# A change to a kernel

A Trainium2 kernel in Tile for eight cores. Each change is traced through the code before it is run; then its result is given, and at the end why.

## The inputs

From the reference program:

~~~python
kernel_name = 'mk_decoder_postln_d1_seqx_r8_79df36'
~~~

The reference program's inputs, by name, type and shape, before any split over the cores:

~~~text
x: bfloat16 [1, 1024, 128]
ctx_1024: bfloat16 [1, 6404, 128]
L0_attn_Wu: bfloat16 [128, 128]
L0_attn_bu: bfloat16 [128]
L0_attn_Wv: bfloat16 [128, 128]
L0_attn_bv: bfloat16 [128]
L0_attn_W1: bfloat16 [64, 64]
L0_attn_b1: bfloat16 [64]
L0_attn_W2: bfloat16 [64, 64]
L0_attn_b2: bfloat16 [64]
L0_attn_W3: bfloat16 [64, 128]
L0_attn_b3: bfloat16 [128]
L0_attn_Wo: bfloat16 [128, 128]
L0_attn_bo: bfloat16 [128]
L0_xattn_ln_l_w: bfloat16 [128]
L0_xattn_ln_l_b: bfloat16 [128]
L0_xattn_ln_c_w: bfloat16 [128]
L0_xattn_ln_c_b: bfloat16 [128]
L0_xattn_Wq: bfloat16 [128, 1024]
L0_xattn_Wkv: bfloat16 [128, 2048]
L0_xattn_Wo: bfloat16 [1024, 128]
L0_xattn_bo: bfloat16 [128]
L0_ffn_Wr: bfloat16 [8, 128]
L0_ffn_We: bfloat16 [8, 128, 128]
~~~

## The kernel

This version passes the check below.

~~~python
import math
import ml_dtypes
import numpy as np
import concourse.bass as bass
import concourse.tile as tile
from concourse import mybir
from concourse.kernels.custom_comms.mesh import tile_mesh_einops_device
BF = mybir.dt.bfloat16
F32 = mybir.dt.float32
ACT = mybir.ActivationFunctionType
ALU = mybir.AluOpType
AX = mybir.AxisListType
ENG = mybir.EngineType
C8 = ("core_a", "core_b", "hbm")
GROUPS = [list(range(8))]
EPS = 1e-5
CAP = 385
E11 = float(np.exp(11.0))
EM11 = float(np.exp(-11.0))
def input_shard_spec():
    return {
        "L0_attn_Wu": (None, C8),
        "L0_attn_bu": (C8,),
        "L0_attn_Wv": (None, C8),
        "L0_attn_bv": (C8,),
        "L0_attn_W3": (None, C8),
        "L0_attn_b3": (C8,),
        "L0_xattn_Wq": (None, C8),
        "L0_xattn_Wo": (C8, None),
    }
def _tables():
    bf = ml_dtypes.bfloat16
    L, E = 1024, 64
    pos = np.arange(L, dtype=np.float64)[:, None]
    div = np.exp(np.arange(0, E, 2, dtype=np.float64) * -(math.log(10000.0) / E))
    pe = np.zeros((L, E))
    pe[:, 0::2] = np.sin(pos * div)
    pe[:, 1::2] = np.cos(pos * div)
    peT = pe.T.astype(np.float32)
    hi = peT.astype(bf)
    lo = (peT - hi.astype(np.float32)).astype(bf)
    pe_hl = np.concatenate([hi, lo], 0)
    th = np.pi * (2 * np.arange(128) + 1) / 256.0
    r = np.arange(128)
    t = np.arange(256)
    fwd = np.concatenate([np.cos(np.outer(r, th)), -np.sin(np.outer(r, th))], 1)
    inv = np.concatenate([np.cos(np.outer(th, t)), -np.sin(np.outer(th, t))], 1) / 128.0
    eye = np.eye(128)
    cen = eye - 1.0 / 128
    up = np.triu(np.ones((128, 128)), 1)
    sel = np.tile(np.eye(16), (8, 1))
    sel2 = np.zeros((128, 12))
    sel2[:24] = np.tile(np.eye(12), (2, 1))
    dec = np.exp(-0.01 * (np.arange(8)[None, :] * 128 + np.arange(128)[:, None])).astype(np.float32)
    dhi = dec.astype(bf)
    dlo = (dec - dhi.astype(np.float32)).astype(bf)
    ca = np.concatenate([eye, fwd, dhi, dlo], 1).astype(np.float32).astype(bf)
    cb = np.concatenate([inv, cen, up, sel, sel2], 1).astype(np.float32).astype(bf)
    return pe_hl, ca, cb
def kernel(tc, ins, outs):
    nc = tc.nc
    out = outs[0]
    pe_np, ca_np, cb_np = _tables()
    pe_d = nc.inline_tensor(pe_np, name="tab_pe")
    ca_d = nc.inline_tensor(ca_np, name="tab_ca")
    cb_d = nc.inline_tensor(cb_np, name="tab_cb")
    pid = nc.partition_id()
    with (
        tc.sbuf_pool(name="const", bufs=1) as cp,
        tc.sbuf_pool(name="work", bufs=1) as wp,
        tc.sbuf_pool(name="ptile", bufs=7) as pp,
        tc.sbuf_pool(name="ep", bufs=2) as ep,
        tc.psum_pool(name="psS", bufs=2) as psS,
        tc.psum_pool(name="psO", bufs=1) as psO,
        tc.psum_pool(name="psM", bufs=2) as psM,
        tc.manual_schedule(engines={ENG.PE, ENG.Activation, ENG.DVE}),
    ):
        def bank():
            return psM.tile([128, 512], F32, name="m", tag="m")
        def bankb():
            return psM.tile([128, 1024], BF, name="mb", tag="m")
        def obank():
            return psO.tile([128, 512], F32, name="oda"), psO.tile([128, 512], F32, name="odb")
        def sbank():
            return psS.tile([128, 2, 512], F32, name="S", tag="S")
        mm = nc.tensor.matmul
        V, A = nc.vector, nc.scalar
        pe = cp.tile([128, 1024], BF, name="pe")
        ca = cp.tile([128, 400], BF, name="ca")
        cb = cp.tile([128, 796], BF, name="cb")
        x_nat = cp.tile([128, 8, 128], BF, name="x_nat")
        cx = cp.tile([128, 6, 128], BF, name="cx")
        cxe = cp.tile([128, 2, 128], BF, name="cxe")
        cxt = cp.tile([4, 128], BF, name="cxt")
        w1 = cp.tile([128, 64], BF, name="w1")
        w2 = cp.tile([128, 64], BF, name="w2")
        w3 = cp.tile([128, 16], BF, name="w3")
        b12 = cp.tile([128, 2], BF, name="b12")
        wuv = cp.tile([128, 32], BF, name="wuv")
        row = cp.tile([1, 48], BF, name="row")
        colsb = cp.tile([128, 6], BF, name="colsb")
        dec = cp.tile([128, 8], F32, name="dec")
        wo1 = cp.tile([128, 128], BF, name="wo1")
        wq = cp.tile([128, 128], BF, name="wq")
        wkv = cp.tile([128, 2, 1024], BF, name="wkv")
        wkvo = cp.tile([128, 2, 128], BF, name="wkvo")
        wo2 = cp.tile([128, 128], BF, name="wo2")
        wr_n = cp.tile([8, 128], BF, name="wr_n")
        we = cp.tile([128, 8, 128], BF, name="we")
        ctx = ins["ctx_1024"][0]
        def rowload(eng, a, n, name):
            eng.dma_start(row[0:1, a : a + n], ins[name][:].unsqueeze(0))
        def colload(eng, dst, name):
            eng.dma_start(dst, ins[name][:].unsqueeze(1))
        def dup(eng, dst, name, n):
            src = ins[name][:, :] if n > 1 else ins[name][:].unsqueeze(1)
            eng.dma_start(dst, src.unsqueeze(0).to_broadcast([2, 64, n]))
        nc.sync.dma_start(pe[:], pe_d[:, :])
        dup(nc.scalar, w1[:], "L0_attn_W1", 64)
        dup(nc.scalar, b12[:, 0:1], "L0_attn_b1", 1)
        nc.sync.dma_start(x_nat[:], ins["x"][0].rearrange("(p a) d -> p a d", a=8))
        nc.sync.dma_start(ca[:], ca_d[:, :])
        dup(nc.sync, w2[:], "L0_attn_W2", 64)
        dup(nc.sync, b12[:, 1:2], "L0_attn_b2", 1)
        nc.sync.dma_start(wuv[:, 0:16], ins["L0_attn_Wu"][:, :])
        nc.sync.dma_start(wuv[:, 16:32], ins["L0_attn_Wv"][:, :])
        nc.sync.dma_start(cx[:], ctx[bass.ds(pid * 768, 768), :].rearrange("(p j) d -> p j d", j=6))
        wkv_v = ins["L0_xattn_Wkv"][:, :].rearrange("d (g n) -> d g n", g=2)
        dup(nc.gpsimd, w3[:], "L0_attn_W3", 16)
        rowload(nc.gpsimd, 0, 16, "L0_attn_bu")
        rowload(nc.gpsimd, 16, 16, "L0_attn_bv")
        rowload(nc.gpsimd, 32, 16, "L0_attn_b3")
        colload(nc.sync, colsb[:, 3:4], "L0_xattn_ln_c_w")
        colload(nc.sync, colsb[:, 4:5], "L0_xattn_ln_c_b")
        nc.sync.dma_start(wkv[:], wkv_v)
        nc.sync.dma_start(cb[:], cb_d[:, :])
        nc.sync.dma_start(wo1[:], ins["L0_attn_Wo"][:, :])
        nc.sync.dma_start(wq[:], ins["L0_xattn_Wq"][:, :])
        colload(nc.sync, colsb[:, 0:1], "L0_attn_bo")
        colload(nc.sync, colsb[:, 1:2], "L0_xattn_ln_l_w")
        colload(nc.sync, colsb[:, 2:3], "L0_xattn_ln_l_b")
        colload(nc.sync, colsb[:, 5:6], "L0_xattn_bo")
        nc.sync.dma_start(cxe[:], ctx[6144:6400, :].rearrange("(p j) d -> p j d", j=2))
        nc.sync.dma_start(cxt[:], ctx[6400:6404, :])
        nc.sync.dma_start(wkvo[:], wkv_v[:, :, bass.ds(pid * 128, 128)])
        nc.sync.dma_start(wo2[:], ins["L0_xattn_Wo"][:, :])
        nc.sync.dma_start(wr_n[:], ins["L0_ffn_Wr"][:, :])
        ident = ca[:, 0:128]
        fwd = ca[:, 128:384]
        inv = cb[:, 0:512]
        cen = cb[:, 512:640]
        upm = cb[:, 640:768]
        sel = cb[:, 768:784]
        sel2 = cb[0:24, 784:796]
        A.preload_act_table_set("gelu_apprx_tanh_and_others")
        ones = cp.tile([128, 128], BF, name="ones")
        V.memset(ones[:], 1.0)
        w3z = cp.tile([128, 2, 16], BF, name="w3z")
        V.memset(w3z[:], 0.0)
        avg = cp.tile([128, 128], BF, name="avg")
        V.memset(avg[:], 1.0 / 128)
        epsb = cp.tile([128, 2], F32, name="epsb")
        V.memset(epsb[:, 0:1], EPS)
        V.memset(epsb[:, 1:2], EPS * EPS)
        mhalf = cp.tile([128, 16], F32, name="mhalf")
        V.memset(mhalf[:], -0.5)
        econ = cp.tile([128, 2], F32, name="econ")
        V.memset(econ[:], float(np.e))
        kTz = cp.tile([128, 4, 2, 128], BF, name="kTz")
        V.memset(kTz[:], 0.0)
        def prsqrt(o, i, R, n):
            nc.gpsimd.tensor_scalar(o, i, EPS, None, op0=ALU.add)
            nc.gpsimd.tensor_tensor(o, o, mhalf[0:R, 0:n], op=ALU.pow)
        def stats(srcs, mv_):
            R = mv_.shape[0]
            sts = [ep.tile([128, 6], F32, name=f"bst{j}") for j in range(len(srcs))]
            for st, src in zip(sts, srcs):
                V.bn_stats(st[0:R, :], src)
            for j, st in enumerate(sts):
                V.bn_aggr(mv_[:, j, :], st[0:R, :])
        mvs = [wp.tile([128, 2, 2], F32, name=f"mv{h}") for h in range(3)]
        crs = [wp.tile([128, 2], F32, name=f"crs{h}") for h in range(3)]
        cns = [wp.tile([128, 2, 128], BF, name=f"cn{h}") for h in range(3)]
        cTs = [cp.tile([128, 256], BF, name=f"cT{h}") for h in range(3)]
        def cstat(h):
            stats([cx[:, 2 * h + j, :] for j in range(2)], mvs[h])
            prsqrt(crs[h][:], mvs[h][:, :, 1], 128, 2)
        def cnorm(h, eng):
            for j in range(2):
                eng.tensor_scalar(cns[h][:, j, :], cx[:, 2 * h + j, :], mvs[h][:, j, 0:1], crs[h][:, j : j + 1], op0=ALU.subtract, op1=ALU.mult)
        def ctransp(h):
            ps = bankb()
            for j in range(2):
                nc.tensor.transpose(ps[:, j * 128 : j * 128 + 128], cns[h][:, j, :], ident)
            A.activation(cTs[h][:], ps[:, 0:256], ACT.Identity, bias=cols[:, 4:5], scale=cols[:, 3:4])
        kvS = [cp.tile([128, 8, 512], BF, name=f"kvS{h}") for h in range(3)]
        kvR = [cp.tile([128, 8, 512], BF, name=f"kvR{h}") for h in range(3)]
        def kv_unit(h, u, bk, eng):
            if u < 4:
                for g in range(2):
                    c0 = (2 * u + g) * 128
                    mm(bk[:, 256 * g : 256 * g + 256], wkv[:, 0, c0 : c0 + 128], cTs[h][:], start=True, stop=True, skip_group_check=True)
                dst = kvS[h][:, 2 * u : 2 * u + 2, 0:256]
                src = bk.rearrange("p (s c) -> p s c", s=2)
            else:
                j, q = divmod(u - 4, 2)
                mm(bk, cTs[h][:, 128 * j : 128 * j + 128], wkv[:, 1, q * 512 : q * 512 + 512], start=True, stop=True, skip_group_check=True)
                dst = kvS[h][:, 4 * q : 4 * q + 4, 256 + 128 * j : 384 + 128 * j]
                src = bk.rearrange("p (s c) -> p s c", s=4)
            eng(dst, src)
        def kv_send(h):
            tile_mesh_einops_device(tc, kvR[h][:], kvS[h][:], rearrange="R p S f -> S p R f", replica_groups=GROUPS, stream=f"c{h}")
        b12f = cp.tile([128, 2], F32, name="b12f")
        V.tensor_copy(b12f[:, 0:1], b12[:, 0:1])
        sc1 = sbank()
        for hf in range(2):
            hs = slice(64 * hf, 64 * hf + 64)
            mm(sc1[hs, 0, :], w1[:], pe[:, hf * 512 : hf * 512 + 512], start=True, stop=True, skip_group_check=True)
        h1 = wp.tile([128, 512], BF, name="h1")
        A.activation(h1[:], sc1[:, 0, :], ACT.Gelu_apprx_tanh, bias=b12f[:, 0:1])
        xT = cp.tile([128, 1024], BF, name="xT")
        xTv = xT[:].rearrange("d (p a) -> d a p", a=8)
        px = [bankb(), bankb()]
        pxv = [t[:, 0:512].rearrange("d (a p) -> d a p", a=4) for t in px]
        for i in range(4):
            nc.tensor.transpose(pxv[0][:, i, :], x_nat[:, i, :], ident)
        V.tensor_copy(xTv[:, 0:4, :], pxv[0])
        V.tensor_copy(b12f[:, 1:2], b12[:, 1:2])
        for hf in range(2):
            hs = slice(64 * hf, 64 * hf + 64)
            mm(sc1[hs, 1, :], w2[hs, :], h1[hs, :], start=True, stop=True, skip_group_check=True)
        for i in range(4, 8):
            nc.tensor.transpose(pxv[1][:, i - 4, :], x_nat[:, i, :], ident)
        V.tensor_copy(xTv[:, 4:8, :], pxv[1])
        V.tensor_tensor(dec[:], ca[:, 384:392], ca[:, 392:400], op=ALU.add)
        for hf in range(2):
            V.tensor_copy(w3z[64 * hf : 64 * hf + 64, hf, :], w3[64 * hf : 64 * hf + 64, :])
        h2 = wp.tile([128, 512], BF, name="h2")
        A.activation(h2[:], sc1[:, 1, :], ACT.Gelu_apprx_tanh, bias=b12f[:, 1:2])
        A.preload_act_table_set("natural_log_exp_and_others")
        oda, odb = obank()
        pu = oda[:, 0:256].rearrange("p (a c) -> p a c", a=8)
        mm(pu, ones[0:1, :], row[0:1, 0:32].unsqueeze(1).to_broadcast([1, 8, 32]), start=True, stop=False, skip_group_check=True)
        for tb in range(8):
            mm(pu[:, tb, :], xT[:, tb * 128 : tb * 128 + 128], wuv[:], start=False, stop=True, skip_group_check=True)
        vb = wp.tile([128, 8, 16], BF, name="vb")
        V.tensor_copy(vb[:], pu[:, :, 16:32])
        sc2 = sbank()
        ph = sc2[:, 0, 0:128].rearrange("p (a c) -> p a c", a=8)
        mm(ph, ones[0:1, :], row[0:1, 32:48].unsqueeze(1).to_broadcast([1, 8, 16]), start=True, stop=False, skip_group_check=True)
        for tb in range(8):
            mm(ph[:, tb, :], h2[:, (tb % 4) * 128 : (tb % 4) * 128 + 128], w3z[:, tb // 4, :], start=False, stop=True, skip_group_check=True)
        hd = wp.tile([128, 8, 16], BF, name="hd")
        V.tensor_tensor(hd[:], ph, dec[:].unsqueeze(2).to_broadcast([128, 8, 16]), op=ALU.mult)
        def spectrum(bk, src):
            pv = bk.rearrange("p (b a c) -> p b a c", b=2, a=8)
            for ri in range(2):
                mm(pv[:, ri], fwd[:, ri * 128 : ri * 128 + 128], src, start=True, stop=True, skip_group_check=True)
            return pv
        pv = spectrum(odb[:, 0:256], vb[:])
        sc3 = sbank()
        pvh = spectrum(sc3[:, 0, 0:256], hd[:])
        vri = wp.tile([128, 2, 8, 16], BF, name="vri")
        vsw = wp.tile([128, 2, 8, 16], BF, name="vsw")
        hri = wp.tile([128, 2, 8, 16], BF, name="hri")
        V.tensor_copy(vri[:], pv)
        A.copy(hri[:], pvh)
        A.activation(vsw[:, 0], pv[:, 1], ACT.Copy, scale=-1.0)
        A.copy(vsw[:, 1], pv[:, 0])
        ub = wp.tile([128, 8, 16], F32, name="ub")
        A.copy(ub[:], pu[:, :, 0:16])
        cols = cp.tile([128, 6], F32, name="cols")
        A.copy(cols[:, 3:5], colsb[:, 3:5])
        cstat(0)
        py = bank()
        pyv = py[:, 0:256].rearrange("p (b a c) -> p b a c", b=2, a=8)
        AC, VC = A.copy, V.tensor_copy
        kva, kvb_ = sbank(), sbank()
        kbs = [oda[:], odb[:], kva[:, 0, :], kvb_[:, 0, :]]
        for k in range(8):
            for w, src in ((0, vri), (1, vsw)):
                n = 8 - k
                t = wp.tile([128, 2, 8, 16], BF, name=f"t{w}{k}")
                hb = hri[:, w, k, :].unsqueeze(1).unsqueeze(1).to_broadcast([128, 2, n, 16])
                V.tensor_tensor(t[:, :, 0:n, :], src[:, :, 0:n, :], hb, op=ALU.mult)
                mm(pyv[:, :, k:8, :], ident, t[:, :, 0:n, :], start=(k == 0 and w == 0), stop=(k == 7 and w == 1), skip_group_check=True)
            if k == 2:
                cnorm(0, V)
                ctransp(0)
            if k >= 6:
                kv_unit(0, k - 6, kbs[k - 6], AC)
        ys = wp.tile([128, 2, 8, 16], BF, name="ys")
        V.tensor_copy(ys[:], pyv)
        kv_unit(0, 2, kbs[2], AC)
        cstat(1)
        ps = bank()
        pc = ps[:, 0:128].rearrange("p (a c) -> p a c", a=8)
        for ri in range(2):
            mm(pc, inv[:, ri * 256 : ri * 256 + 128], ys[:, ri], start=(ri == 0), stop=False, skip_group_check=True)
        for ri in range(2):
            mm(pc[:, 1:8, :], inv[:, ri * 256 + 128 : ri * 256 + 256], ys[:, ri, 0:7, :], start=False, stop=(ri == 1), skip_group_check=True)
        yb = wp.tile([128, 8, 16], BF, name="yb")
        V.tensor_tensor(yb[:], pc, ub[:], op=ALU.mult)
        kv_unit(0, 3, kbs[3], AC)
        cstat(2)
        ysend = wp.tile([16, 1024], BF, name="ysend")
        pt = bankb()
        for tb in range(8):
            nc.tensor.transpose(pt[0:16, tb * 128 : tb * 128 + 128], yb[:, tb, :], ident)
        V.tensor_copy(ysend[:, 0:512], pt[0:16, 0:512])
        kv_unit(0, 4, kbs[0], AC)
        A.copy(ysend[:, 512:1024], pt[0:16, 512:1024])
        yT = cp.tile([128, 1024], BF, name="yT")
        tile_mesh_einops_device(tc, yT[:], ysend[:], repeat="R c n -> S (R c) n", replica_groups=GROUPS, stream="y")
        for u in range(5, 8):
            kv_unit(0, u, kbs[u % 4], AC)
        kv_send(0)
        cnorm(1, V)
        ctransp(1)
        V.tensor_copy(cols[:, 0:3], colsb[:, 0:3])
        wm = wp.tile([128, 1], F32, name="wm")
        V.tensor_reduce(wm[:], wo1[:], axis=AX.X, op=ALU.add)
        wqf = cp.tile([128, 128], BF, name="wqf")
        V.tensor_scalar(wqf[:], wq[:], cols[:, 1:2], 0.125, op0=ALU.mult, op1=ALU.mult)
        wmn = wp.tile([128, 128], BF, name="wmn")
        V.tensor_scalar(wmn[:], avg[:], wm[:], -1.0, op0=ALU.mult, op1=ALU.mult)
        ps = bank()
        mm(ps[:, 0:1], wq[:], colsb[:, 2:3], start=True, stop=True, skip_group_check=True)
        mm(ps[:, 1:2], cen, colsb[:, 0:1], start=True, stop=True, skip_group_check=True)
        mm(ps[:, 2:3], cen, colsb[:, 5:6], start=True, stop=True, skip_group_check=True)
        bcol = cp.tile([128, 3], F32, name="bcol")
        V.tensor_copy(bcol[:], ps[:, 0:3])
        V.tensor_scalar(bcol[:, 0:1], bcol[:, 0:1], 0.125, None, op0=ALU.mult)
        b_q, b_o1, b_o2 = [bcol[:, i : i + 1] for i in range(3)]
        kv_unit(1, 0, kbs[0], AC)
        kv_unit(1, 1, kbs[1], VC)
        cnorm(2, V)
        ctransp(2)
        for u in range(2, 5):
            kv_unit(1, u, kbs[u % 4], VC if u % 2 else AC)
        x1 = cp.tile([128, 1024], F32, name="x1")
        qT = cp.tile([128, 1024], BF, name="qT")
        def zmm(dst, sl):
            mm(dst, cen, xT[:, sl], start=True, stop=False)
            mm(dst, wo1[:], yT[:, sl], start=False, stop=False)
            mm(dst, wmn[:], yT[:, sl], start=False, stop=True)
        s0 = slice(0, 256)
        pzb, pvb = bank(), bank()
        pz, pvar = pzb[:, 0:256], pvb[:, 0:256]
        zmm(pz, s0)
        sq = ep.tile([128, 256], BF, name="sq1")
        A.activation(sq[:], pz, ACT.Square, bias=b_o1)
        mm(pvar, avg[:], sq[:], start=True, stop=True)
        kv_unit(1, 5, kbs[1], VC)
        l2 = ep.tile([128, 256], F32, name="l2")
        A.activation(l2[:], pvar, ACT.Ln, bias=epsb[:, 1:2], scale=1.0 + EPS)
        A.activation(l2[:], l2[:], ACT.Exp, scale=-0.5)
        lat = ep.tile([128, 256], BF, name="lat")
        V.scalar_tensor_tensor(lat[:], pz, b_o1, l2[:], op0=ALU.add, op1=ALU.mult)
        zt = sbank()
        mm(zt[:, 0, 0:256], wqf[:], lat[:], start=True, stop=True)
        l1 = ep.tile([128, 256], F32, name="l1")
        A.activation(l1[:], pvar, ACT.Ln, bias=epsb[:, 0:1])
        A.activation(l1[:], l1[:], ACT.Exp, scale=-0.5)
        V.tensor_scalar(qT[:, s0], zt[:, 0, 0:256], b_q, None, op0=ALU.add)
        kv_unit(1, 6, oda[:], AC)
        kv_unit(1, 7, odb[:], VC)
        kv_send(1)
        wrT = cp.tile([128, 8], BF, name="wrT")
        vT = cp.tile([128, 128], BF, name="vT")
        Pt = cp.tile([128, 2, 256], BF, name="Pt")
        kE = cp.tile([128, 256], BF, name="kE")
        vE = cp.tile([128, 2, 128], BF, name="vE")
        def bg_kv():
            V.scalar_tensor_tensor(x1[:, s0], pz, b_o1, l1[:], op0=ALU.add, op1=ALU.mult)
            yield 0, 396
            for u in range(8):
                kv_unit(2, u, bank()[:], VC)
                yield (1 if u % 2 else 0), 600
            kv_send(2)
        def bg_first():
            mve = wp.tile([128, 2, 2], F32, name="mve")
            mvt = wp.tile([4, 1, 2], F32, name="mvt")
            stats([cxe[:, j, :] for j in range(2)], mve)
            stats([cxt[:]], mvt)
            rse = wp.tile([128, 2], F32, name="rse")
            prsqrt(rse[:], mve[:, :, 1], 128, 2)
            rst = wp.tile([4, 1], F32, name="rst")
            prsqrt(rst[:], mvt[:, :, 1], 4, 1)
            yield 1, 850
            zs = wp.tile([128, 768], F32, name="zs")
            sqr = wp.tile([128, 768], BF, name="sqr")
            V.memset(we[:, 0, 0:2], 0.0)
            nc.sync.dma_start(we[:], ins["L0_ffn_We"][:, :, :].rearrange("e d f -> d e f"))
            for c in range(3):
                cs = slice(256 * c, 256 * c + 256)
                ps = bank()
                zmm(ps[:, 0:256], slice(256 + 256 * c, 512 + 256 * c))
                V.tensor_scalar(zs[:, cs], ps[:, 0:256], b_o1, None, op0=ALU.add)
                V.tensor_tensor(sqr[:, cs], zs[:, cs], zs[:, cs], op=ALU.mult)
                yield 1, 730
            ps = bank()
            for b in range(6):
                mm(ps[:, b : b + 1], sqr[:, 128 * b : 128 * b + 128], avg[:, 0:1], start=True, stop=True, skip_group_check=True)
            rr = wp.tile([128, 12], F32, name="rr")
            V.tensor_scalar(rr[:, 0:6], ps[:, 0:6], 1.0 + EPS, EPS * EPS, op0=ALU.mult, op1=ALU.add)
            V.tensor_scalar(rr[:, 6:12], ps[:, 0:6], EPS, None, op0=ALU.add)
            nc.gpsimd.tensor_tensor(rr[:], rr[:], mhalf[:, 0:12], op=ALU.pow)
            cne = wp.tile([128, 2, 128], BF, name="cne")
            for j in range(2):
                V.tensor_scalar(cne[:, j, :], cxe[:, j, :], mve[:, j, 0:1], rse[:, j : j + 1], op0=ALU.subtract, op1=ALU.mult)
            cnt = wp.tile([4, 128], BF, name="cnt")
            V.tensor_scalar(cnt[:], cxt[:], mvt[:, 0, 0:1], rst[:], op0=ALU.subtract, op1=ALU.mult)
            yield 1, 850
            psb = bankb()
            for j in range(2):
                nc.tensor.transpose(psb[:, 128 * j : 128 * j + 128], cne[:, j, :], ident)
            nc.tensor.transpose(psb[:, 256:260], cnt[:], ca[0:4, 0:4])
            nc.tensor.transpose(psb[:, 264:272], wr_n[:], ca[0:8, 0:8])
            cTe = wp.tile([128, 260], BF, name="cTe")
            V.tensor_scalar(cTe[:], psb[:, 0:260], cols[:, 3:4], cols[:, 4:5], op0=ALU.mult, op1=ALU.add)
            V.tensor_copy(wrT[:], psb[:, 264:272])
            yield 1, 450
            ps = bank()
            mm(ps[:, 0:260], wkvo[:, 0, :], cTe[:], start=True, stop=True, skip_group_check=True)
            V.tensor_copy(kE[:], ps[:, 0:256])
            for p in range(4):
                for h in range(2):
                    hs = slice(64 * h, 64 * h + 64)
                    V.tensor_copy(kTz[hs, p, h, 32 * p : 32 * p + 4], ps[hs, 256:260])
            yield 1, 850
            ps = bank()
            for j in range(2):
                mm(ps[:, 128 * j : 128 * j + 128], cTe[:, 128 * j : 128 * j + 128], wkvo[:, 1, :], start=True, stop=True, skip_group_check=True)
            for p in range(4):
                mm(ps[32 * p : 32 * p + 4, 256:384], cTe[:, 256:260], wkvo[:, 1, :], start=True, stop=True, skip_group_check=True)
            V.tensor_copy(vE[:], ps[:, 0:256].rearrange("p (j c) -> p j c", j=2))
            for p in range(4):
                V.tensor_copy(vT[32 * p : 32 * p + 4, :], ps[32 * p : 32 * p + 4, 256:384])
            yield 1, 1000
            rhl = wp.tile([128, 24], BF, name="rhl")
            V.tensor_copy(rhl[:, 0:12], rr[:])
            V.tensor_tensor(rhl[:, 12:24], rr[:], rhl[:, 0:12], op=ALU.subtract)
            yield 1, 200
            ps = bankb()
            nc.tensor.transpose(ps[0:24, 0:128], rhl[:], ident)
            rT = wp.tile([24, 128], BF, name="rT")
            V.tensor_copy(rT[:], ps[0:24, 0:128])
            yield 1, 130
            latr = wp.tile([128, 768], BF, name="latr")
            for c in range(3):
                cs = slice(256 * c, 256 * c + 256)
                ps = bank()
                for w in range(2):
                    for b in range(2):
                        k = 6 * w + 2 * c + b
                        mm(ps[:, w * 256 + b * 128 : w * 256 + b * 128 + 128], sel2[:, k : k + 1].to_broadcast([24, 128]), rT[:], start=True, stop=True, skip_group_check=True)
                V.tensor_tensor(latr[:, cs], zs[:, cs], ps[:, 0:256], op=ALU.mult)
                V.tensor_tensor(x1[:, 256 + 256 * c : 512 + 256 * c], zs[:, cs], ps[:, 256:512], op=ALU.mult)
                yield 1, 700
                ps = bank()
                mm(ps[:, 0:256], wqf[:], latr[:, cs], start=True, stop=True)
                V.tensor_scalar(qT[:, 256 + 256 * c : 512 + 256 * c], ps[:, 0:256], b_q, None, op0=ALU.add)
                yield 1, 400
            ps = bank()
            pst = ps[:].rearrange("k (h q) -> k h q", h=2)
            for h in range(2):
                for p in range(4):
                    mm(pst[:, h, :], kTz[:, p, h, :], qT[:, 256 * p : 256 * p + 256], start=(p == 0), stop=(p == 3), skip_group_check=True)
            yield 1, 0
            A.activation(Pt[:], pst, ACT.Exp)
            yield 1, 0
            V.tensor_scalar(Pt[:], Pt[:], E11, EM11, op0=ALU.min, op1=ALU.max)
        masks = cp.tile([128, 8, 8], BF, name="masks")
        NQ = 256
        def epilogue(p, os, last):
            G = V if last else nc.gpsimd
            qs = slice(p * NQ, p * NQ + NQ)
            ld = ep.tile([128, NQ], F32, name="ld")
            on = ep.tile([128, NQ], BF, name="on")
            if last:
                A.activation(ld[:], os[:, 1, :], ACT.Ln)
                A.activation(ld[:], ld[:], ACT.Exp, scale=-1.0)
            else:
                for g in range(4):
                    gs = slice(g * 64, g * 64 + 64)
                    V.reciprocal(ld[:, gs], os[:, 1, gs])
                    yield 0, 540
            V.tensor_tensor(on[:], os[:, 0, :], ld[:], op=ALU.mult)
            yield 1, 340
            ps = bank()
            mm(ps[:, 0:NQ], wo2[:], on[:], start=True, stop=True)
            pout = ep.tile([128, NQ], BF, name="pout")
            V.tensor_copy(pout[:], ps[:, 0:NQ])
            rs = ep.tile([128, NQ], BF, name="rs")
            tile_mesh_einops_device(tc, rs[:], pout[:], rearrange="R (S a) n -> S (R a) n", replica_groups=GROUPS, stream="e")
            yield 4, 340
            ps = bank()
            mm(ps[0:16, 0:NQ], sel, rs[:], start=True, stop=True)
            a16 = ep.tile([16, NQ], BF, name="a16")
            V.tensor_copy(a16[:], ps[0:16, 0:NQ])
            at = ep.tile([128, NQ], BF, name="at")
            tile_mesh_einops_device(tc, at[:], a16[:], repeat="R c n -> S (R c) n", replica_groups=GROUPS, stream="e")
            yield 4, 340
            ps = bank()
            mm(ps[:, 0:NQ], cen, at[:], start=True, stop=True)
            zc = ep.tile([128, NQ], F32, name="zc")
            V.scalar_tensor_tensor(zc[:], ps[:, 0:NQ], b_o2, x1[:, qs], op0=ALU.add, op1=ALU.add)
            yield 0, 400
            zh = ep.tile([128, NQ], BF, name="zh")
            V.tensor_copy(zh[:], zc[:])
            zl = ep.tile([128, NQ], BF, name="zl")
            V.tensor_tensor(zl[:], zc[:], zh[:], op=ALU.subtract)
            sq = ep.tile([128, NQ], BF, name="sq2")
            if last:
                A.activation(sq[:], zc[:], ACT.Square)
            else:
                yield 0, 540
                V.tensor_tensor(sq[:], zh[:], zh[:], op=ALU.mult)
            yield 1, 200
            ps = bank()
            lgp = ps[:, 256:274]
            for i in range(2):
                ts = slice(i * 128, i * 128 + 128)
                mm(lgp[:, 8 * i : 8 * i + 8], zh[:, ts], wrT[:], start=(i == 0), stop=False, skip_group_check=True)
                mm(lgp[:, 8 * i : 8 * i + 8], zl[:, ts], wrT[:], start=False, stop=True, skip_group_check=True)
                mm(lgp[:, 16 + i : 17 + i], sq[:, ts], avg[:, 0:1], start=False, stop=True, skip_group_check=True)
                mm(ps[:, ts], zh[:, ts], ident, start=False, stop=False, skip_group_check=True)
                mm(ps[:, ts], zl[:, ts], ident, start=False, stop=True, skip_group_check=True)
            lg = ep.tile([128, 18], F32, name="lg")
            V.tensor_copy(lg[:], lgp)
            rsd = ep.tile([128, 2], F32, name="rsd")
            if last:
                A.activation(rsd[:], lg[:, 16:18], ACT.Ln, bias=epsb[:, 0:1])
                A.activation(rsd[:], rsd[:], ACT.Exp, scale=-0.5)
            else:
                prsqrt(rsd[:], lg[:, 16:18], 128, 2)
            lgv = lg[:, 0:16].rearrange("p (a e) -> p a e", a=2)
            m8 = ep.tile([128, 2, 8], F32, name="m8")
            for i in range(2):
                V.max(m8[:, i, :], lgv[:, i, :])
            mk = masks[:, 2 * p : 2 * p + 2, :]
            V.tensor_tensor(mk, lgv, m8[:, :, 1:2].to_broadcast([128, 2, 8]), op=ALU.is_ge)
            mk1 = ep.tile([128, 2, 8], F32, name="mk1")
            V.tensor_tensor(mk1[:], lgv, m8[:, :, 0:1].to_broadcast([128, 2, 8]), op=ALU.is_ge)
            dm = ep.tile([128, 2], F32, name="dm")
            G.tensor_tensor(dm[:], m8[:, :, 1], m8[:, :, 0], op=ALU.subtract)
            G.tensor_tensor(dm[:], dm[:], rsd[:], op=ALU.mult)
            if last:
                A.activation(dm[:], dm[:], ACT.Exp)
            else:
                G.tensor_tensor(dm[:], econ[:], dm[:], op=ALU.pow)
            yield 1, 550
            pp_ = ps[:, 288:304].rearrange("p (a e) -> p a e", a=2)
            mm(pp_, upm, mk, start=False, stop=False, skip_group_check=True)
            for j in range(2 * p):
                mm(pp_, ones[:], masks[:, j : j + 1, :].to_broadcast([128, 2, 8]), start=False, stop=False, skip_group_check=True)
            mm(pp_[:, 1, :], ones[:], masks[:, 2 * p, :], start=False, stop=True, skip_group_check=True)
            kp = ep.tile([128, 2, 8], F32, name="kp")
            V.scalar_tensor_tensor(kp[:], pp_, float(CAP) - 0.5, mk, op0=ALU.is_lt, op1=ALU.mult)
            acc = ep.tile([128, 2, 128], F32, name="acc")
            V.tensor_copy(acc[:], ps[:, 0:256].rearrange("p (a f) -> p a f", a=2))
            yield 2, 420
            dn = ep.tile([128, 2], F32, name="dn")
            V.tensor_scalar(dn[:], dm[:], 1.0, None, op0=ALU.add)
            V.reciprocal(dn[:], dn[:])
            V.tensor_scalar(dm[:], dn[:], -1.0, 1.0, op0=ALU.mult, op1=ALU.add)
            V.tensor_tensor(dn[:], dn[:], dm[:], op=ALU.subtract)
            yield 0, 560
            wt = ep.tile([128, 2, 8], F32, name="wt")
            V.tensor_tensor(wt[:], mk1[:], dn[:].unsqueeze(2).to_broadcast([128, 2, 8]), op=ALU.mult)
            V.tensor_tensor(wt[:], wt[:], dm[:].unsqueeze(2).to_broadcast([128, 2, 8]), op=ALU.add)
            V.tensor_tensor(wt[:], wt[:], kp[:], op=ALU.mult)
            yield 1, 500
            for g in range(2):
                pxs = [bank(), bank()]
                for i in range(2):
                    mm(pxs[i][:], zh[:, i * 128 : i * 128 + 128], we[:, g * 4 : g * 4 + 4, :].rearrange("d e f -> d (e f)"), start=True, stop=True)
                for e in range(4):
                    for i in range(2):
                        V.scalar_tensor_tensor(
                            acc[:, i, :], pxs[i][:, e * 128 : e * 128 + 128], wt[:, i, g * 4 + e : g * 4 + e + 1], acc[:, i, :], op0=ALU.mult, op1=ALU.add
                        )
                    yield (1 if e == 3 else 0), 530
            mv2 = ep.tile([128, 2, 2], F32, name="mv2")
            sts = [ep.tile([128, 6], F32, name=f"bst2{i}") for i in range(2)]
            for i in range(2):
                V.bn_stats(sts[i][:], acc[:, i, :])
            for i in range(2):
                V.bn_aggr(mv2[:, i, :], sts[i][:])
            rs3 = ep.tile([128, 2], F32, name="rs3")
            G.tensor_tensor(rs3[:], mv2[:, :, 1], rsd[:], op=ALU.mult)
            G.tensor_tensor(rs3[:], rs3[:], rsd[:], op=ALU.mult)
            if last:
                A.activation(rs3[:], rs3[:], ACT.Ln, bias=epsb[:, 0:1])
                A.activation(rs3[:], rs3[:], ACT.Exp, scale=-0.5)
            else:
                prsqrt(rs3[:], rs3[:], 128, 2)
            G.tensor_tensor(rs3[:], rs3[:], rsd[:], op=ALU.mult)
            yield 3, 600
            ob = ep.tile([128, 2, 128], BF, name="ob")
            for i in range(2):
                V.tensor_scalar(ob[:, i, :], acc[:, i, :], mv2[:, i, 0:1], rs3[:, i : i + 1], op0=ALU.subtract, op1=ALU.mult)
            nc.sync.dma_start(out[0, qs, :].rearrange("(a p) f -> p a f", p=128), ob[:])
            yield 1, 520
        def ktile(s):
            if s >= 48:
                return kE[:, 128 * (s - 48) : 128 * (s - 48) + 128], vE[:, s - 48, :]
            h, t = divmod(s, 16)
            r, j = divmod(t, 2)
            return kvR[h][:, r, 128 * j : 128 * j + 128], kvR[h][:, r, 256 + 128 * j : 384 + 128 * j]
        def qk(i):
            p, b = divmod(i, 25)
            S = psS.tile([128, 2, 2, NQ], F32, name="S", tag="S")
            for j in range(2):
                kt = ktile(b * 2 + j)[0]
                for c in range(2):
                    for h in range(2):
                        hs = slice(64 * h, 64 * h + 64)
                        mm(S[64 * c : 64 * c + 64, h, j, :], kt[hs, 64 * c : 64 * c + 64], qT[hs, p * NQ : p * NQ + NQ], start=True, stop=True, skip_group_check=True)
            return S
        ods = {0: None}
        def av(i):
            p, b = divmod(i, 25)
            if b == 0:
                ods[p] = [t[:].rearrange("p (o n) -> p o n", o=2) for t in obank()]
            od, P = ods[p], Ps.pop(i)
            for j in range(2):
                s = b * 2 + j
                vt = ktile(s)[1]
                for oi in range(2):
                    for rh in range(2):
                        rs_ = slice(64 * rh, 64 * rh + 64)
                        for h in range(2):
                            w = vt[rs_, 64 * h : 64 * h + 64] if oi == 0 else ones[rs_, 0:64]
                            mm(od[rh][64 * h : 64 * h + 64, oi, :], w, P[rs_, h, j, :], start=(s == 0 and oi == 0), stop=(s == 49 and rh == 1), skip_group_check=True)
            if b == 24:
                ts = slice(32 * p, 32 * p + 4)
                for oi in range(2):
                    for h in range(2):
                        w = vT[ts, 64 * h : 64 * h + 64] if oi == 0 else ones[ts, 0:64]
                        mm(od[0][64 * h : 64 * h + 64, oi, :], w, Pt[ts, h, :], start=False, stop=True, skip_group_check=True)
        def evac(p):
            od = ods[p]
            o1 = ep.tile([128, 2, NQ], F32, name="o1")
            V.tensor_copy(o1[:], od[1])
            os = ep.tile([128, 2, NQ], F32, name="os")
            V.tensor_tensor(os[:], od[0], o1[:], op=ALU.add)
            return os
        N, LAG = 100, 3
        Ss = {0: qk(0), 1: qk(1)}
        Ps = {}
        bgs = [[bg_kv(), 0], [bg_first(), 1]]
        pending = []
        hold = False
        credit = 0
        def av_next():
            k = pending.pop(0)
            av(k)
            if k % 25 == 24:
                p = k // 25
                return p, evac(p)
            return None
        for i in range(N):
            P = pp.tile([128, 2, 2, NQ], BF, name="P")
            A.activation(P[:], Ss.pop(i)[:], ACT.Exp)
            V.tensor_scalar(P[:], P[:], E11, EM11, op0=ALU.min, op1=ALU.max)
            Ps[i] = P
            credit = min(credit + 600, 900)
            for b in list(bgs):
                while credit > 0 and b[1] <= i:
                    try:
                        w, c = next(b[0])
                        b[1] = i + w
                        credit -= c
                    except StopIteration:
                        bgs.remove(b)
                        break
            if i + 2 < N:
                Ss[i + 2] = qk(i + 2)
            if i >= LAG:
                pending.append(i - LAG)
            if hold:
                hold = False
            else:
                for _ in range(2):
                    if pending:
                        done = av_next()
                        if done:
                            bgs.append([epilogue(*done, False), i + 2])
                            credit -= 1200
                            hold = True
                            break
        pending += range(N - LAG, N)
        print("left", [(b[1]) for b in bgs])
        while pending:
            done = av_next()
        while bgs:
            for _ in bgs.pop(0)[0]:
                pass
        for _ in epilogue(*done, True):
            pass
~~~

## The check

Each version is built for the chip and then run in the instruction-level simulator with its race detector on. The run must end, and the outputs must be finite and agree with the reference within bounds. A version can fail by a data race, a semaphore race, a deadlock, NaN or inf, wrong values, a read of memory that it has not written, or a refusal by the build. The simulator fills memory that was never written with NaN and refuses most reads of bytes that still belong to an earlier tile. Tile gives a tile its slot at its first write; tiles of one tag take their slots in the order in which the code first writes them, while other ready work may be reordered; a deadlock over slots is found when the kernel is built. The race detector takes semaphore waits and drains, with what follows from them, as order. Queue order serves between TensorE's matmuls and transposes, except in the row-tile case below; on another engine it does not order a compute instruction's write after an earlier compute instruction's read, whatever the distance. It also counts as data races, when nothing orders them, two engines on one PSUM bank and 32-partition quadrant, reads included; two matmuls from different row tiles of one tiling mode into one bank and quadrant; and two Pool instructions in which different Q7 cores both read or both write the same 16 partitions, the cores being counted from each operand's start partition. A wait on an engine's compute instruction covers its earlier compute instructions. Most reads of SBUF or PSUM bytes last written under another tensor's name are refused, padding included.

## Change 1, to the kernel above

~~~diff
--- before.py
+++ after.py
@@ -118,18 +118,18 @@
         nc.sync.dma_start(pe[:], pe_d[:, :])
         dup(nc.scalar, w1[:], "L0_attn_W1", 64)
         dup(nc.scalar, b12[:, 0:1], "L0_attn_b1", 1)
+        dup(nc.scalar, w2[:], "L0_attn_W2", 64)
         nc.sync.dma_start(x_nat[:], ins["x"][0].rearrange("(p a) d -> p a d", a=8))
         nc.sync.dma_start(ca[:], ca_d[:, :])
-        dup(nc.sync, w2[:], "L0_attn_W2", 64)
-        dup(nc.sync, b12[:, 1:2], "L0_attn_b2", 1)
-        nc.sync.dma_start(wuv[:, 0:16], ins["L0_attn_Wu"][:, :])
-        nc.sync.dma_start(wuv[:, 16:32], ins["L0_attn_Wv"][:, :])
-        nc.sync.dma_start(cx[:], ctx[bass.ds(pid * 768, 768), :].rearrange("(p j) d -> p j d", j=6))
-        wkv_v = ins["L0_xattn_Wkv"][:, :].rearrange("d (g n) -> d g n", g=2)
+        dup(nc.gpsimd, b12[:, 1:2], "L0_attn_b2", 1)
         dup(nc.gpsimd, w3[:], "L0_attn_W3", 16)
         rowload(nc.gpsimd, 0, 16, "L0_attn_bu")
         rowload(nc.gpsimd, 16, 16, "L0_attn_bv")
         rowload(nc.gpsimd, 32, 16, "L0_attn_b3")
+        nc.sync.dma_start(cx[:], ctx[bass.ds(pid * 768, 768), :].rearrange("(p j) d -> p j d", j=6))
+        nc.sync.dma_start(wuv[:, 0:16], ins["L0_attn_Wu"][:, :])
+        nc.sync.dma_start(wuv[:, 16:32], ins["L0_attn_Wv"][:, :])
+        wkv_v = ins["L0_xattn_Wkv"][:, :].rearrange("d (g n) -> d g n", g=2)
         colload(nc.sync, colsb[:, 3:4], "L0_xattn_ln_c_w")
         colload(nc.sync, colsb[:, 4:5], "L0_xattn_ln_c_b")
         nc.sync.dma_start(wkv[:], wkv_v)
@@ -153,6 +153,8 @@
         sel = cb[:, 768:784]
         sel2 = cb[0:24, 784:796]
         A.preload_act_table_set("gelu_apprx_tanh_and_others")
+        kTz = cp.tile([128, 4, 2, 128], BF, name="kTz")
+        V.memset(kTz[:], 0.0)
         ones = cp.tile([128, 128], BF, name="ones")
         V.memset(ones[:], 1.0)
         w3z = cp.tile([128, 2, 16], BF, name="w3z")
@@ -166,8 +168,9 @@
         V.memset(mhalf[:], -0.5)
         econ = cp.tile([128, 2], F32, name="econ")
         V.memset(econ[:], float(np.e))
-        kTz = cp.tile([128, 4, 2, 128], BF, name="kTz")
-        V.memset(kTz[:], 0.0)
+        warm = bank()
+        for _ in range(7):
+            mm(warm[:], ones[:], kTz[:].rearrange("p a b c -> p (a b c)")[:, 0:512], start=True, stop=True, skip_group_check=True)
         def prsqrt(o, i, R, n):
             nc.gpsimd.tensor_scalar(o, i, EPS, None, op0=ALU.add)
             nc.gpsimd.tensor_tensor(o, o, mhalf[0:R, 0:n], op=ALU.pow)
@@ -188,11 +191,14 @@
         def cnorm(h, eng):
             for j in range(2):
                 eng.tensor_scalar(cns[h][:, j, :], cx[:, 2 * h + j, :], mvs[h][:, j, 0:1], crs[h][:, j : j + 1], op0=ALU.subtract, op1=ALU.mult)
-        def ctransp(h):
+        def ctransp(h, eng=None):
             ps = bankb()
             for j in range(2):
                 nc.tensor.transpose(ps[:, j * 128 : j * 128 + 128], cns[h][:, j, :], ident)
-            A.activation(cTs[h][:], ps[:, 0:256], ACT.Identity, bias=cols[:, 4:5], scale=cols[:, 3:4])
+            if eng is None:
+                A.activation(cTs[h][:], ps[:, 0:256], ACT.Identity, bias=cols[:, 4:5], scale=cols[:, 3:4])
+            else:
+                eng.tensor_scalar(cTs[h][:], ps[:, 0:256], cols[:, 3:4], cols[:, 4:5], op0=ALU.mult, op1=ALU.add)
         kvS = [cp.tile([128, 8, 512], BF, name=f"kvS{h}") for h in range(3)]
         kvR = [cp.tile([128, 8, 512], BF, name=f"kvR{h}") for h in range(3)]
         def kv_unit(h, u, bk, eng):
@@ -209,7 +215,7 @@
                 src = bk.rearrange("p (s c) -> p s c", s=4)
             eng(dst, src)
         def kv_send(h):
-            tile_mesh_einops_device(tc, kvR[h][:], kvS[h][:], rearrange="R p S f -> S p R f", replica_groups=GROUPS, stream=f"c{h}")
+            tile_mesh_einops_device(tc, kvR[h][:], kvS[h][:], rearrange="R p S f -> S p R f", replica_groups=GROUPS, stream=f"c{h % 2}")
         b12f = cp.tile([128, 2], F32, name="b12f")
         V.tensor_copy(b12f[:, 0:1], b12[:, 0:1])
         sc1 = sbank()
@@ -226,43 +232,44 @@
             nc.tensor.transpose(pxv[0][:, i, :], x_nat[:, i, :], ident)
         V.tensor_copy(xTv[:, 0:4, :], pxv[0])
         V.tensor_copy(b12f[:, 1:2], b12[:, 1:2])
+        V.tensor_tensor(dec[:], ca[:, 384:392], ca[:, 392:400], op=ALU.add)
         for hf in range(2):
             hs = slice(64 * hf, 64 * hf + 64)
             mm(sc1[hs, 1, :], w2[hs, :], h1[hs, :], start=True, stop=True, skip_group_check=True)
         for i in range(4, 8):
             nc.tensor.transpose(pxv[1][:, i - 4, :], x_nat[:, i, :], ident)
         V.tensor_copy(xTv[:, 4:8, :], pxv[1])
-        V.tensor_tensor(dec[:], ca[:, 384:392], ca[:, 392:400], op=ALU.add)
         for hf in range(2):
             V.tensor_copy(w3z[64 * hf : 64 * hf + 64, hf, :], w3[64 * hf : 64 * hf + 64, :])
         h2 = wp.tile([128, 512], BF, name="h2")
         A.activation(h2[:], sc1[:, 1, :], ACT.Gelu_apprx_tanh, bias=b12f[:, 1:2])
         A.preload_act_table_set("natural_log_exp_and_others")
+        sc2 = sbank()
+        ph = sc2[:, 0, 0:128].rearrange("p (a c) -> p a c", a=8)
+        for tb in range(8):
+            mm(ph[:, tb, :], h2[:, (tb % 4) * 128 : (tb % 4) * 128 + 128], w3z[:, tb // 4, :], start=(tb == 0), stop=False, skip_group_check=True)
+        mm(ph, ones[0:1, :], row[0:1, 32:48].unsqueeze(1).to_broadcast([1, 8, 16]), start=False, stop=True, skip_group_check=True)
+        hd = wp.tile([128, 8, 16], BF, name="hd")
+        V.tensor_tensor(hd[:], ph, dec[:].unsqueeze(2).to_broadcast([128, 8, 16]), op=ALU.mult)
         oda, odb = obank()
         pu = oda[:, 0:256].rearrange("p (a c) -> p a c", a=8)
-        mm(pu, ones[0:1, :], row[0:1, 0:32].unsqueeze(1).to_broadcast([1, 8, 32]), start=True, stop=False, skip_group_check=True)
         for tb in range(8):
-            mm(pu[:, tb, :], xT[:, tb * 128 : tb * 128 + 128], wuv[:], start=False, stop=True, skip_group_check=True)
+            mm(pu[:, tb, :], xT[:, tb * 128 : tb * 128 + 128], wuv[:], start=(tb == 0), stop=False, skip_group_check=True)
+        mm(pu, ones[0:1, :], row[0:1, 0:32].unsqueeze(1).to_broadcast([1, 8, 32]), start=False, stop=True, skip_group_check=True)
         vb = wp.tile([128, 8, 16], BF, name="vb")
         V.tensor_copy(vb[:], pu[:, :, 16:32])
-        sc2 = sbank()
-        ph = sc2[:, 0, 0:128].rearrange("p (a c) -> p a c", a=8)
-        mm(ph, ones[0:1, :], row[0:1, 32:48].unsqueeze(1).to_broadcast([1, 8, 16]), start=True, stop=False, skip_group_check=True)
-        for tb in range(8):
-            mm(ph[:, tb, :], h2[:, (tb % 4) * 128 : (tb % 4) * 128 + 128], w3z[:, tb // 4, :], start=False, stop=True, skip_group_check=True)
-        hd = wp.tile([128, 8, 16], BF, name="hd")
-        V.tensor_tensor(hd[:], ph, dec[:].unsqueeze(2).to_broadcast([128, 8, 16]), op=ALU.mult)
         def spectrum(bk, src):
             pv = bk.rearrange("p (b a c) -> p b a c", b=2, a=8)
             for ri in range(2):
                 mm(pv[:, ri], fwd[:, ri * 128 : ri * 128 + 128], src, start=True, stop=True, skip_group_check=True)
             return pv
-        pv = spectrum(odb[:, 0:256], vb[:])
         sc3 = sbank()
         pvh = spectrum(sc3[:, 0, 0:256], hd[:])
+        pv = spectrum(odb[:, 0:256], vb[:])
         vri = wp.tile([128, 2, 8, 16], BF, name="vri")
         vsw = wp.tile([128, 2, 8, 16], BF, name="vsw")
         hri = wp.tile([128, 2, 8, 16], BF, name="hri")
+        cstat(0)
         V.tensor_copy(vri[:], pv)
         A.copy(hri[:], pvh)
         A.activation(vsw[:, 0], pv[:, 1], ACT.Copy, scale=-1.0)
@@ -271,7 +278,6 @@
         A.copy(ub[:], pu[:, :, 0:16])
         cols = cp.tile([128, 6], F32, name="cols")
         A.copy(cols[:, 3:5], colsb[:, 3:5])
-        cstat(0)
         py = bank()
         pyv = py[:, 0:256].rearrange("p (b a c) -> p b a c", b=2, a=8)
         AC, VC = A.copy, V.tensor_copy
@@ -316,7 +322,7 @@
             kv_unit(0, u, kbs[u % 4], AC)
         kv_send(0)
         cnorm(1, V)
-        ctransp(1)
+        ctransp(1, V)
         V.tensor_copy(cols[:, 0:3], colsb[:, 0:3])
         wm = wp.tile([128, 1], F32, name="wm")
         V.tensor_reduce(wm[:], wo1[:], axis=AX.X, op=ALU.add)
@@ -334,10 +340,8 @@
         b_q, b_o1, b_o2 = [bcol[:, i : i + 1] for i in range(3)]
         kv_unit(1, 0, kbs[0], AC)
         kv_unit(1, 1, kbs[1], VC)
+        kv_unit(1, 2, kbs[2], AC)
         cnorm(2, V)
-        ctransp(2)
-        for u in range(2, 5):
-            kv_unit(1, u, kbs[u % 4], VC if u % 2 else AC)
         x1 = cp.tile([128, 1024], F32, name="x1")
         qT = cp.tile([128, 1024], BF, name="qT")
         def zmm(dst, sl):
@@ -351,7 +355,8 @@
         sq = ep.tile([128, 256], BF, name="sq1")
         A.activation(sq[:], pz, ACT.Square, bias=b_o1)
         mm(pvar, avg[:], sq[:], start=True, stop=True)
-        kv_unit(1, 5, kbs[1], VC)
+        kv_unit(1, 3, kbs[3], VC)
+        kv_unit(1, 4, kbs[0], VC)
         l2 = ep.tile([128, 256], F32, name="l2")
         A.activation(l2[:], pvar, ACT.Ln, bias=epsb[:, 1:2], scale=1.0 + EPS)
         A.activation(l2[:], l2[:], ACT.Exp, scale=-0.5)
@@ -363,8 +368,9 @@
         A.activation(l1[:], pvar, ACT.Ln, bias=epsb[:, 0:1])
         A.activation(l1[:], l1[:], ACT.Exp, scale=-0.5)
         V.tensor_scalar(qT[:, s0], zt[:, 0, 0:256], b_q, None, op0=ALU.add)
-        kv_unit(1, 6, oda[:], AC)
-        kv_unit(1, 7, odb[:], VC)
+        kv_unit(1, 5, odb[:], AC)
+        kv_unit(1, 6, oda[:], VC)
+        kv_unit(1, 7, odb[:], AC)
         kv_send(1)
         wrT = cp.tile([128, 8], BF, name="wrT")
         vT = cp.tile([128, 128], BF, name="vT")
@@ -373,7 +379,8 @@
         vE = cp.tile([128, 2, 128], BF, name="vE")
         def bg_kv():
             V.scalar_tensor_tensor(x1[:, s0], pz, b_o1, l1[:], op0=ALU.add, op1=ALU.mult)
-            yield 0, 396
+            ctransp(2, V)
+            yield 1, 750
             for u in range(8):
                 kv_unit(2, u, bank()[:], VC)
                 yield (1 if u % 2 else 0), 600
@@ -666,7 +673,7 @@
             A.activation(P[:], Ss.pop(i)[:], ACT.Exp)
             V.tensor_scalar(P[:], P[:], E11, EM11, op0=ALU.min, op1=ALU.max)
             Ps[i] = P
-            credit = min(credit + 600, 900)
+            credit = min(credit + (720 if i < 25 else 600), 900)
             for b in list(bgs):
                 while credit > 0 and b[1] <= i:
                     try:
~~~

### Trace

1. The diff, in order.
- Loads: `w2` moves to the scalar queue, `b12[:, 1:2]` to gpsimd; `cx` goes ahead of `wuv`. Destinations are unchanged.
- `kTz` and its memset move up; `warm = bank()` (psM, tag "m", bufs 2) gets seven matmuls.
- `ctransp` gains `eng`; with one, a `tensor_scalar` replaces the ScalarE activation.
- `kv_send` uses stream `c{h % 2}`, so sends 0 and 2 share "c0".
- `dec` add moves up; `ph` precedes `pu`; both bias matmuls move to the end of their groups; `pvh` precedes `pv`; `cstat(0)` moves up.
- `ctransp(1, V)`; `ctransp(2)` moves into `bg_kv`; `kv_unit(1, 2..7)` are moved in the code or change engine, on the same banks kva, kvb_, oda, odb.
- `bg_kv` first yield becomes `1, 750`; credit is 720 for i < 25.

2. Loads. Each moved load writes the same bytes of the same tile before any reader in code. `dup` on gpsimd and scalar is the form `w3` and `w1` already use, with no cast or transpose. `wkv_v` is assigned before `wkv` and `wkvo` use it. Tile places the semaphores on consumers, so a different queue only shifts timing.

3. Warm-up operands. `ones` [128,128] and `kTz` are memset above the matmuls. `kTz` flattens to 1024 columns; 0:512 gives an output of 512 fp32, exactly one bank. Seven start=True writes come from the same full-array tile, in TensorE order. The later DVE writes to `kTz[hs, p, h, ...]` in `bg_first` follow these reads through a tracked write-after-read. `warm` is never read; its release depends on its matmuls alone.

4. Does `warm` starve tag "m"? First writes run warm, px[0], px[1]. Warm and px[0] hold the two slots; px[1] needs warm's slot, free when the seven matmuls end, and these depend only on memsets. `py` then follows px[0]'s copy out, and `ctransp(0)` uses the other slot while `py` lives. No cycle appears.

5. Bias at the end. For `ph`, tb=0 has start=True: by the Trainium skill's PSUM page this clears the bits of the whole bank on the four quadrants written (M=128). tb=1..7 write disjoint 16-column slices with clear bits, hence overwrite. The bias matmul then finds all 128 columns set and adds. `pu` in oda does likewise with 32-column slices, 256 columns in all. No other group is open in either bank. The K=1 bias and K=128 products do not occupy different row tiles of one mode; that pairing already existed, in the other order. The values equal the earlier sums apart from fp32 rounding order.

6. Slots of psS (two, each two banks). First writes run sc1, sc2, sc3, kva, kvb_. sc2 takes the second slot; sc3 waits for sc1, last read by the `h2` activation, earlier in code; kva waits for sc2 (`hd`), kvb_ for sc3 (`hri`). `ph` is ahead of `pu`, and `pvh` ahead of `pv`; no wait runs backwards.

7. `hd` needs `dec`, `w3z`, `h2` and `row`: all are written above it, `dec` now before the second convolution matmul. `cstat(0)` needs only `cx`, `mhalf` and its own tiles; `cols` is not touched by it. `cnorm(0, V)` still comes later.

8. `ctransp` on DVE. One PSUM input (bf16, read), two fp32 [128,1] scalars from `cols`, bf16 SBUF output. `cTe` is built in the same shape of instruction. mult then add is `scale*in + bias`, with `cols[:, 3:5]` written by ScalarE before. The values match.

9. The units' banks. kva: (1,2). kvb_: (1,3). oda: (1,0), (1,4), (1,6). odb: (1,1), (1,5), (1,7). All eight u are present. Is kva or kvb_ touched after `zt = sbank()`? Units 2 and 3 precede the `zt` matmul, and 5..7 use oda/odb, so `zt` and the first `qk` tiles get slots. (1,7) rewrites odb after ScalarE's read of (1,5), a tracked wait with that read already queued. The new `obank()` in `av(0)` comes after all of them. `kv_send(1)` follows the last unit.

10. `ctransp(2, V)` in `bg_kv`. `pz` holds one "m" slot until the `x1` instruction, the line just above; `pvb` was last read by the first `l1` activation. The transpose therefore has a slot without waiting on anything later. `cns[2]` is written by the retained `cnorm(2, V)`.

11. Does the changed credit emit a writer after its reader? i=0: 720-750=-30. i=1: 690, units 0 and 1, -510. i=2..5: units 2..5, ending at -30. i=6: units 6 and 7. i=7: 210, `kv_send(2)`, then `bg_first` step one, -640. `kvR[2]` is first read by `qk(16)`, emitted at i=14: in order.

12. `bg_first` onward: projections at i=8, 9, 10; `rr` i=11; none at i=12; `cTe` i=13; `kE` i=14 (needed by `qk(24)` at i=22); `vE` i=15; `rhl` 16; `rT` 17; `qT[:, 256:512]` at i=19 (needed by `qk(25)` at i=23); the last `qT` i=23; `pst` i=24; Exp into `Pt` i=25; clamp i=26. `av(24)` is popped at i=27, after both. Under the old credit the same writes came later, so this margin grows. At i=27 credit is 900-1200=-300 and the first epilogue proceeds at 600 as before.

13. Shared stream "c0". Could an increment of send 2 meet a wait of send 0? The helper's body is not printed. Stream "e" is used by every epilogue twice, with two different patterns, and a peer may begin the next use while another core still waits on the previous one; that printed use needs the helper to keep successive uses of a stream apart. Sends 0 and 2 have identical shapes and pattern, distinct `kvS`/`kvR`, and the same order on every core. The printed lines show no fault, though whatever the helper allocates per stream is unseen.

14. Forecast. No data, slot or bit fault was found. The riskiest new access is the second transfer on "c0"; the repeated `stream="e"` calls are what supports it, with the helper itself unseen. The riskiest local one is the late bias into `ph`/`pu`, closed by `start=(tb == 0)` being the only bit clear in its bank. The version is expected to pass.

Verdict before the run: it passes the check (chance of passing: 84 in 100).

### Result

The version passed the check.

## Why change 1 passed

A near version read memory that it had not written, or went out of bounds:

~~~text
concourse.bass_interp.WorkerFailure: Worker process crashed during simulation: 1 (exit code 1), 2 (exit code 1), 3 (exit code 1), 4 (exit code 1), 5 (exit code 1), 6 (exit code 1), 7 (exit code 1), 8 (exit code 1)
Worker 1 raised RuntimeError: Attempt to read data for sbuf tensor Pt_496 (id: 102) accessed memory that's uninitialized
(The other workers' errors are in this exception's `raised`, and on stderr.)
~~~

From that version to this one:

~~~diff
--- before.py
+++ after.py
@@ -674,5 +674,5 @@
             V.tensor_scalar(P[:], P[:], E11, EM11, op0=ALU.min, op1=ALU.max)
             Ps[i] = P
-            credit = min(credit + 600, 900)
+            credit = min(credit + (720 if i < 25 else 600), 900)
             for b in list(bgs):
                 while credit > 0 and b[1] <= i:
~~~

The tightest place is `Pt`. The background generator `bg_first` writes it with `A.activation(Pt[:], pst, ACT.Exp)`, and `av(24)` reads it in `if b == 24:`. Tile tracks dependencies in code order, so the write must be issued first. With `LAG` 3 and one block popped per trip, `av(24)` is issued in trip i=27, after that trip's background steps.

The credit decides when `Exp` is issued. With 720 for i < 25, `kv_send(2)` comes at i=7, the last `qT` piece at i=23, `pst` at i=24, `Exp` at i=25 and the clamp at i=26.

The near version differs only in `credit + 600`. The `yield 1, 750` after `ctransp(2, V)` leaves -150 at i=0, and the eight units run one per trip from i=1 to i=8. `kv_send(2)` falls at i=9, the last `qT` at i=26, `pst` at i=27 and `Exp` at i=28. `av(24)` therefore reads `Pt` unwritten at i=27, which is the message's `Pt_496`.

The earlier passing kernel also used 600, but its `yield 0, 396` let unit 0 run at i=0, so `Exp` fell at i=27, just ahead of `av(24)`. The rule, a read must be issued after its write, comes from the code and the message.

The trace in hindsight. The forecast was right. Step 12 decided it: it placed `Exp` at i=25, the clamp at i=26 and `av(24)` at i=27, and a recount gives the same trips. Step 11's credits (-30, -510, -30 after i=5, -640 at i=7) also recount correctly. Step 14 named the shared "c0" stream and the late bias as riskiest; the near run shows the `Pt` order was the place that breaks when the credit line is missing, although step 12 had closed it. Step 13 rested on the helper's unseen body; the pass shows no fault there in the simulator, and the chip was not run.

To carry over. When a change alters the cost or wait of a background step that a credit counter paces, recount the trip in which every later write of each generator on that counter is issued, and compare it with the trip of its first reader.
